# A change to a kernel

A Trainium2 kernel in raw Bass for eight cores. Each change is traced through the code before it is run; then its result is given, and at the end why.

## The inputs

The reference program's inputs, by name, type and shape, before any split over the cores:

~~~text
L0_attn_x: float32 [8, 2048, 1024]
L0_attn_Wq: float32 [1024, 1024]
L0_attn_Wk: float32 [1024, 1024]
L0_attn_Wv: float32 [1024, 1024]
L0_attn_Wo: float32 [1024, 1024]
L0_ffn_cn_w1: float32 [1024, 1024]
L0_ffn_cn_b1: float32 [1024]
L0_ffn_cn_w2: float32 [1024, 512]
L0_ffn_cn_b2: float32 [512]
L0_ffn_cn_w3: float32 [512, 256]
L0_ffn_cn_b3: float32 [256]
L0_ffn_cn_w4: float32 [256, 1]
L0_ffn_cn_b4: float32 [1]
L0_ffn_gc_w1: float32 [1024, 512]
L0_ffn_gc_b1: float32 [512]
L0_ffn_gc_w2: float32 [512, 256]
L0_ffn_gc_b2: float32 [256]
L0_ffn_gc_w3: float32 [256, 1]
L0_ffn_gc_b3: float32 [1]
L0_ffn_adaptive_range: float32 [1]
~~~

## The kernel

This version passes the check below. Parts that the changes do not touch are left out, as marked.

~~~python
import numpy as np
import concourse.bass as bass
import concourse.mybir as mybir
from concourse.bass_utils import run_bass_kernel_spmd
from contextlib import ExitStack
F32 = mybir.dt.float32
F16 = mybir.dt.float16
AF = mybir.ActivationFunctionType
ALU = mybir.AluOpType
AX = mybir.AxisListType
S = 2048
D = 1024
NCH = 8
NTT = 16
NKT = 16
QT = 512
NQT = 4
FT = 256
NF = S // FT
NCY = 3 * NF
NG = NCH * NQT
BATCH = 3
RING = 8
DEN_SCALE = 2048.0
LN_EPS = 1e-5
ATT_EPS = 1e-6
LN_GROUPS = [(0, 2), (2, 4), (4, 8), (8, 12), (12, 16)]
WARM = 32
FILL = [(0, 10), (10, 18), (18, 24)]
QK_AHEAD = 13
QK_FILL = [[2, 1, 3], [2, 1, 3], [0, 0, 0]]
QK_LAST = [[2, 1, 3], [2, 1, 3], [2, 2, 0]]
KV = [1, 5, 10]
def build_nc():
    nc = bass.Bass("TRN2", target_bir_lowering=False)
    x_h = nc.dram_tensor("x", [S, D], F32, kind="ExternalInput")
    wqT = nc.dram_tensor("wqT", [D, D], F32, kind="ExternalInput")
    wkT = nc.dram_tensor("wkT", [D, D], F32, kind="ExternalInput")
    wvT = nc.dram_tensor("wvT", [D, D], F32, kind="ExternalInput")
    woT = nc.dram_tensor("woT", [D, D], F32, kind="ExternalInput")
    w1_h = nc.dram_tensor("w1", [D, D], F32, kind="ExternalInput")
    w2_h = nc.dram_tensor("w2", [D, 512], F32, kind="ExternalInput")
    w3_h = nc.dram_tensor("w3", [512, 256], F32, kind="ExternalInput")
    gw1_h = nc.dram_tensor("gw1", [D, 512], F32, kind="ExternalInput")
    gw2_h = nc.dram_tensor("gw2", [512, 256], F32, kind="ExternalInput")
    ident_s = nc.dram_tensor("ident", [128, 128], F32, kind="ExternalInput")
    bias_s = nc.dram_tensor("bias", [128, 20], F32, kind="ExternalInput")
    sc3_s = nc.dram_tensor("sc3", [1, 3], F32, kind="ExternalInput")
    w4gc_s = nc.dram_tensor("w4gc", [128, 4], F32, kind="ExternalInput")
    out_h = nc.dram_tensor("out", [S, D], F32, kind="ExternalOutput")
    qk_d = nc.dram_tensor("qk_d", [2 * NCH, 128, 2 * S], F16, kind="Internal")
    v_d = nc.dram_tensor("v_d", [S, D], F32, kind="Internal")
    with ExitStack() as ctx:
        def sbt(name, shape, dt=F32):
            return ctx.enter_context(nc.sbuf_tensor(name, shape, dt))
        def sem(name):
            return ctx.enter_context(nc.semaphore(name))
        A = sbt("slotA", [128, 16384])
        B = sbt("slotB", [128, 16384])
        C = sbt("slotC", [128, 16384])
        A16 = A.bitcast(F16)
        B16 = B.bitcast(F16)
        C16 = C.bitcast(F16)
        wblk = [sbt("wblk0", [128, 1024]), sbt("wblk1", [128, 1024])]
        co = sbt("co", [128, 6 * FT])
        ident = sbt("identb", [128, 128])
        bias = sbt("biasb", [128, 20])
        sc3 = sbt("sc3b", [128, 3])
        w4gc = sbt("w4gcb", [128, 4])
        ones16 = sbt("ones16", [128, 64], F16)
        small = sbt("small", [128, 240])
        ps = [ctx.enter_context(nc.psum_tensor(f"sc{i}", [128, 1024], F32)) for i in range(3)]
        acc_b = ctx.enter_context(nc.psum_tensor("accp", [128, 512], F32))
        den_b = ctx.enter_context(nc.psum_tensor("denp", [128, 512], F32))
        bank = [ps[i // 2][:, (i % 2) * 512:(i % 2) * 512 + 512] for i in range(6)]
        bank += [acc_b[:, :], den_b[:, :]]
        acc = [acc_b, den_b]
        th, ka, kb, km, al, be = (co[:, i * FT:(i + 1) * FT] for i in range(6))
        x_in = [sem(f"x_in{r}") for r in range(8)]
        ident_in = sem("ident_in")
        const_in = sem("const_in")
        w1_in = [sem("w1_in0"), sem("w1_in1")]
        w2_in = sem("w2_in")
        w3_in = sem("w3_in")
        gw_in = sem("gw_in")
# ... lines 86 to 93 left out
        out_st = [sem("out_st0"), sem("out_st1")]
        ms_done = sem("ms_done")
        bn_done = sem("bn_done")
        ag_done = sem("ag_done")
# ... lines 98 to 129 left out
        wvh_done = sem("wvh_done")
        wvl_done = sem("wvl_done")
        vprj_done = sem("vprj_done")
        va_done = sem("va_done")
        wbh_done = sem("wbh_done")
        wbl_done = sem("wbl_done")
        prj_done = sem("prj_done")
        qkhi_done = sem("qkhi_done")
        qklo_done = sem("qklo_done")
        wos_done = sem("wos_done")
        sc_done = sem("sc_done")
        sig_done = sem("sig_done")
        av_done = sem("av_done")
        asum_done = sem("asum_done")
        raw_done = sem("raw_done")
        dhi_done = sem("dhi_done")
        dlo_done = sem("dlo_done")
        den_done = sem("den_done")
        rcp_done = sem("rcp_done")
        nrm_done = sem("nrm_done")
        ahi_done = sem("ahi_done")
        alo_done = sem("alo_done")
        wo_done = sem("wo_done")
        res_done = sem("res_done")
        tw_done = sem("tw_done")
        oadd_done = sem("oadd_done")
        block = ctx.enter_context(nc.Block())
        xn_hi = A16[:, 0:16384]
        xn_lo = A16[:, 16384:32768]
        xhv = xn_hi.rearrange("p (c t) -> p c t", c=NCH)
        xlv = xn_lo.rearrange("p (c t) -> p c t", c=NCH)
        wo_hi = A16[:, 0:8192]
        wo_lo = A16[:, 8192:16384]
        xre = [A[:, 8192 + r * 1024: 9216 + r * 1024] for r in range(2)]
        rest = [A[:, 10240 + r * 1024: 11264 + r * 1024] for r in range(2)]
        outt = [A[:, 12288 + r * 1024: 13312 + r * 1024] for r in range(2)]
        asum = [A[:, 14336 + r * 1024: 15360 + r * 1024] for r in range(2)]
        den_hi = co.bitcast(F16)[:, 2048:3072]
        den_lo = A16[:, 22528:23552]
        raw = co[:, 0:512]
        recip = co[:, 512:1024]
        x_sb = [B[:, r * 1024:(r + 1) * 1024] for r in range(8)]
        w1_st = [[B[:, r * 2048 + e * 1024: r * 2048 + (e + 1) * 1024] for e in range(2)] for r in range(2)]
        gw1_sb = B[:, 4096:8192]
        w3_st = B[:, 4096:5120]
        gw2_sb = co[:, 0:1024]
        xnt = [B[:, 8192 + r * 1024: 9216 + r * 1024] for r in range(2)]
        axn = B[:, 10240:11264]
        tmp = axn
        vst = [B[:, 11264 + r * 512: 11776 + r * 512] for r in range(4)]
        w16 = [(B16[:, o:o + 1024], B16[:, o + 1024:o + 2048]) for o in (26624, 28672)]
        qkst = [B16[:, 30720:31744], B16[:, 31744:32768]]
        u_sb = B[:, 0:2048]
        v_uv = B[:, 2048:4096]
# ... lines 184 to 221 left out
        def sums_upto(i):
            return (i // NKT) * 15 + max(i % NKT, 1)
        def batch_of(n):
            return (n * NKT + NKT - 1) // BATCH
        def ln_group(t):
            return [t < hi for _, hi in LN_GROUPS].index(True)
        def x_tile(t):
            return bass.AP(x_h, t * 128 * 1024, [[1024, 128], [1, 1024]])
        def rows(src, kc, n):
            return bass.AP(src, kc * 128 * n, [[n, 128], [1, n]])
        def chunks(src, nk, n):
            return bass.AP(src, 0, [[n, 128], [128 * n, nk], [1, n]])
        def v_cols(i):
            return bass.AP(wvT, (i % 2) * 512 * D + (i // 2) * 512, [[D, 128], [128 * D, 4], [1, 512]])
        def qk_fill(f, c, k):
            tile = QK_FILL if f + 1 < NF else QK_LAST
            flat = tile[0] + tile[1] + tile[2]
            ahead = 2 * QK_AHEAD + 2 + f * sum(QK_FILL[0] + QK_FILL[1] + QK_FILL[2])
            lo = ahead + sum(flat[:3 * c + k])
            return lo, lo + flat[3 * c + k]
        def qk_ends(f, c, gaps):
            lo, hi = qk_fill(f, c, gaps[0])[0], qk_fill(f, c, gaps[-1])[1]
            return range(lo // 2, hi // 2)
        def qk_store(g):
            return bass.AP(qk_d, (g // 4) * 128 * 2 * S + (g % 4) * QT, [[2 * S, 128], [S, 2], [1, QT]])
        def qk_rows(n):
            return bass.AP(qk_d, n * 128 * 2 * S, [[2 * S, 128], [1, 2 * S]])
        def v_pair(pair):
            return bass.AP(v_d, pair * 128, [[D, 128], [128 * D, NKT], [1, 128]])
        def pair_cols(src, pair):
            return bass.AP(src, pair * 128, [[D, 128], [128 * D, 8], [1, 128]])
        def two(a):
            return a.unsqueeze(1).broadcast_to([128, 2, FT])
        def as2(a):
            return a.rearrange("p (c t) -> p c t", c=2)
        @block.sync
        def _(sp):
# ... lines 259 to 299 left out
            def pair_loads(pair):
                r = pair % 2
                sp.dma_start(q_hl[r], qk_rows(2 * pair)).then_inc(qkv_in[r], 16)
                sp.dma_start(k_hl[r], qk_rows(2 * pair + 1)).then_inc(qkv_in[r], 16)
                sp.dma_start(v_sb[r].rearrange("p (t o) -> p t o", t=NKT),
                             v_pair(pair)).then_inc(qkv_in[r], 16)
            for g in range(8 * NCH):
# ... lines 307 to 324 left out
                if g + 1 == qk_fill(NF - 1, 0, 0)[0] // 2:
# ... lines 326 to 331 left out
                    pair_loads(1)
            sp.wait_ge(prj_done, 8 * NCH)
            for kc in range(6):
                if kc >= 2:
                    sp.wait_ge(wos_done, 2 * (kc - 1))
                sp.dma_start(xre[kc % 2], rows(woT, kc, D)).then_inc(wo_in[kc % 2], 16)
            for r in range(2):
                sp.wait_ge(qk_st[r], 16 * 4 * NCH)
            for pair in range(2, NCH):
                sp.wait_ge(sc_done, 64 * (pair - 1))
# ... lines 342 to 364 left out
        def _(pool):
            pool.wait_ge(xnt_done, 2)
            pool.tensor_tensor(axn, xnt[0], xnt[1], ALU.add).then_inc(axn_done, 1)
            for t in range(2, NTT):
                pool.wait_ge(xnt_done, t + 1)
                pool.wait_ge(axn_done, t - 1)
                pool.tensor_tensor(axn, axn, xnt[t % 2], ALU.add).then_inc(axn_done, 1)
        @block.tensor
        def _(pe):
            def transposes(t):
                pe.wait_ge(xnt_done, t + 1)
                if t >= 2:
                    pe.wait_ge(xlo_done, t - 1)
                for c in range(NCH):
                    tp = pe.transpose(ps[t % 2][:, c * 128:(c + 1) * 128],
                                      xnt[t % 2][:, c * 128:(c + 1) * 128], ident[:, :])
                tp.then_inc(xtp_done, 1)
# ... lines 382 to 398 left out
            def queries_keys(lo, hi, f=None):
                for hh in range(lo, hi):
# ... lines 401 to 419 left out
                    if part == 1:
                        mm.then_inc(prj_done, 1)
            def layer1(f, lo, hi):
                for u in range(lo, hi):
# ... lines 424 to 462 left out
            pe.wait_ge(axn_done, 15)
            pe.wait_ge(ms_done, 3)
            pe.wait_ge(va_done, 2 * NTT - 1)
            for c in range(NCH):
# ... lines 467 to 497 left out
            for f in range(NF):
                for c in range(3):
# ... lines 500 to 519 left out
                    queries_keys(*qk_fill(f, c, 0), f)
                    if c == 2 and f + 1 < NF:
                        layer1(f + 1, *FILL[0])
                    for kc in range(4):
# ... lines 524 to 526 left out
                        for oc in range(2):
# ... lines 528 to 532 left out
                            if kc == 3:
                                mm.then_inc(c3_done, 1)
                    if c == 0 and f > 0:
                        pe.wait_ge(kv_done, 10 * f)
                        for h in range(2):
                            hs = slice(h * 128, (h + 1) * 128)
                            pe.matmul(bank[7][:, 2 * h:2 * h + 1], km[0:1, hs], one[0:1, :],
                                      start=True, stop=True)
                            mm = pe.matmul(bank[7][:, 2 * h + 1:2 * h + 2], ka[0:1, hs], one[0:1, :],
                                           start=True, stop=True)
                        mm.then_inc(abt_done, 1)
                    queries_keys(*qk_fill(f, c, 1), f)
                    if c == 2 and f + 1 < NF:
                        layer1(f + 1, *FILL[1])
                    pe.wait_ge(sp_done, 7 * (cy + 1))
# ... lines 548 to 555 left out
                    queries_keys(*qk_fill(f, c, 2), f)
                    if c == 2 and f + 1 < NF:
                        layer1(f + 1, *FILL[2])
            def score_step(i):
                kt, qc, pair = i % NKT, (i // NKT) % NQT, i // 64
                q, k = q_hl[pair % 2], k_hl[pair % 2]
                b = ps[i % 3]
# ... lines 563 to 566 left out
                else:
                    pe.wait_ge(qklo_done, 8 * NCH - 2 + 2 * min(i, 1))
                kh, kl = slice(kt * 128, (kt + 1) * 128), slice(S + kt * 128, S + (kt + 1) * 128)
                qh, ql = slice(qc * QT, (qc + 1) * QT), slice(S + qc * QT, S + (qc + 1) * QT)
                pe.matmul(b[:, 0:512], k[0:64, kh], q[0:64, qh], start=True, stop=False)
                pe.matmul(b[:, 512:1024], k[64:128, kh], q[64:128, qh], start=True, stop=False)
                pe.matmul(b[:, 0:512], k[0:64, kl], q[0:64, qh], start=False, stop=False)
                pe.matmul(b[:, 512:1024], k[64:128, kl], q[64:128, qh], start=False, stop=False)
                pe.matmul(b[:, 0:512], k[0:64, kh], q[0:64, ql], start=False, stop=True)
                pe.matmul(b[:, 512:1024], k[64:128, kh], q[64:128, ql],
                          start=False, stop=True).then_inc(sc_done, 1)
            def value_step(i):
                kt, n, pair = i % NKT, i // NKT, i // 64
                v, w, b = v_sb[pair % 2], sig[i % RING], acc[n % 2]
                pe.wait_ge(sig_done, i + 1)
                if kt == 0 and n == 1:
                    pe.wait_ge(ab_done, NF)
                elif kt == 0 and n > 1:
                    pe.wait_ge(rcp_done, n - 1)
                pe.matmul(b[0:64, :], v[:, kt * 128: kt * 128 + 64], w[:, 0:512],
                          start=(kt == 0), stop=(kt == NKT - 1))
                pe.matmul(b[64:128, :], v[:, kt * 128 + 64: kt * 128 + 128], w[:, 512:1024],
                          start=(kt == 0), stop=(kt == NKT - 1)).then_inc(av_done, 1)
            def denominators(n):
                pe.wait_ge(dlo_done, n + 1)
                pe.wait_ge(raw_done, n + 1)
                b = acc[n % 2]
                pe.matmul(b[0:64, :], ones16[:, :], den_hi[:, 0:512], start=True, stop=False)
                pe.matmul(b[64:128, :], ones16[:, :], den_hi[:, 512:1024], start=True, stop=False)
                pe.matmul(b[0:64, :], ones16[:, :], den_lo[:, 0:512], start=False, stop=True)
                pe.matmul(b[64:128, :], ones16[:, :], den_lo[:, 512:1024],
                          start=False, stop=True).then_inc(den_done, 1)
            steps = NG * NKT
            ended = 0
            for b in range((steps + BATCH - 1) // BATCH + 1):
                for i in range(b * BATCH, min((b + 1) * BATCH, steps)):
                    score_step(i)
                if b == 1:
                    pe.wait_ge(kv_done, 10 * NF)
                    for h in range(2):
                        hs = slice(h * 128, (h + 1) * 128)
                        pe.matmul(bank[7][:, 2 * h:2 * h + 1], km[0:1, hs], one[0:1, :],
                                  start=True, stop=True)
                        mm = pe.matmul(bank[7][:, 2 * h + 1:2 * h + 2], ka[0:1, hs], one[0:1, :],
                                       start=True, stop=True)
                    mm.then_inc(abt_done, 1)
                for i in range(max(b - 1, 0) * BATCH, min(b * BATCH, steps)):
                    value_step(i)
                if ended < NG and b - 1 == batch_of(ended) + 2:
                    denominators(ended)
                    ended += 1
            pe.wait_ge(wos_done, 16)
            pe.wait_ge(sig_done, NG * NKT)
            for t in range(NTT):
                if t == 1:
                    denominators(NG - 1)
                if t >= 3:
                    pe.wait_ge(oadd_done, t - 2)
                pe.wait_ge(alo_done, 29 + t // 4)
                for h in range(2):
                    for kc in range(NCH):
                        o = kc * S + t * 128
                        w = kc * 1024 + h * 512
                        b = bank[2 * (t % 3) + h]
                        pe.matmul(b, at_hi[:, o:o + 128], wo_hi[:, w:w + 512],
                                  start=(kc == 0), stop=False)
                        pe.matmul(b, at_hi[:, o:o + 128], wo_lo[:, w:w + 512],
                                  start=False, stop=False)
                        mm = pe.matmul(b, at_lo[:, o:o + 128], wo_hi[:, w:w + 512],
                                       start=False, stop=(kc == NCH - 1))
                    if h == 1 or t == NTT - 1:
                        mm.then_inc(wo_done, 1)
        @block.vector
        def _(dve):
            dve.memset(ones16[:, :], 1.0 / DEN_SCALE).then_inc(ms_done, 1)
            dve.memset(inv_s, 1.0 / S).then_inc(ms_done, 1)
            dve.memset(one, 1.0).then_inc(ms_done, 1)
            def stats(t):
                g = ln_group(t)
                r = t - LN_GROUPS[g][0]
                dve.wait_ge(x_in[t % 8], 16 * (t // 8 + 1))
                for h in range(2):
                    dve.bn_stats(bnst[:, r * 12 + h * 6: r * 12 + h * 6 + 6],
                                 x_sb[t % 8][:, h * 512:(h + 1) * 512]).then_inc(bn_done, 1)
                dve.wait_ge(bn_done, 2 * (t + 1))
                if g > 0 and r == 0:
                    dve.wait_ge(lnv, 7 * g)
                dve.bn_aggr(mv[:, 2 * r:2 * r + 2], bnst[:, r * 12:(r + 1) * 12]).then_inc(ag_done, 1)
            def scales(g):
                lo, hi = LN_GROUPS[g]
                gs, k = slice(lo, hi), hi - lo
                ve, r0, lt = ve4[:, 0:k], r04[:, 0:k], lt4[:, 0:k]
                dve.wait_ge(ag_done, hi)
                dve.tensor_scalar(ve, mvv[:, 0:k, 1], LN_EPS, None, ALU.add).then_inc(lnv, 1)
                dve.wait_ge(std_done, g + 1)
                dve.reciprocal(r0, std4[:, 0:k]).then_inc(lnv, 1)
                dve.wait_ge(lnv, 7 * g + 2)
                dve.tensor_tensor(lt, r0, r0, ALU.mult).then_inc(lnv, 1)
                dve.wait_ge(lnv, 7 * g + 3)
                dve.tensor_tensor(lt, lt, ve, ALU.mult).then_inc(lnv, 1)
                dve.wait_ge(lnv, 7 * g + 4)
                dve.tensor_scalar(lt, lt, -0.5, 1.5, ALU.mult, ALU.add).then_inc(lnv, 1)
                dve.wait_ge(lnv, 7 * g + 5)
                dve.tensor_tensor(rstd[:, gs], r0, lt, ALU.mult).then_inc(lnv, 1)
                dve.wait_ge(lnv, 7 * g + 6)
                dve.scalar_tensor_tensor(nmr[:, gs], mvv[:, 0:k, 0], -1.0, rstd[:, gs],
                                         ALU.mult, ALU.mult).then_inc(lnv, 1)
            def low_half(t):
                ts_ = slice(t * 128, (t + 1) * 128)
                dve.wait_ge(xhi_done, t + 1)
                dve.tensor_tensor(xlv[:, :, ts_], ps[t % 2].ap().rearrange("p (c t) -> p c t", c=NCH),
                                  xhv[:, :, ts_], ALU.subtract).then_inc(xlo_done, 1)
            def value_weights(i):
                h, ks = i // 4, slice((i % 4) * 1024, (i % 4 + 1) * 1024)
                dve.wait_ge(wvh_done, i + 1)
                dve.tensor_tensor(wv_lo[h][:, ks], wv_st[h][:, ks], wv_hi[h][:, ks],
                                  ALU.subtract).then_inc(wvl_done, 1)
            stats(0)
            stats(1)
            scales(0)
            stats(2)
            stats(3)
            low_half(0)
            scales(1)
            for i in range(4):
                value_weights(i)
            for t in range(4, NTT):
                stats(t)
                if t % 4 == 3:
                    scales(ln_group(t))
                if t > 4:
                    low_half(t - 4)
            for t in range(NTT - 4, NTT):
                low_half(t)
                if t < NTT - 2:
                    value_weights(2 * (t - (NTT - 4)) + 4)
                    value_weights(2 * (t - (NTT - 4)) + 5)
            dve.wait_ge(w2_in, 16)
            dve.wait_ge(wvl_done, 8)
            dve.tensor_copy(w2_hl[0], w2_st).then_inc(w2s_done, 1)
            dve.wait_ge(w2s_done, 1)
            dve.tensor_tensor(w2_hl[1], w2_st, w2_hl[0], ALU.subtract).then_inc(w2s_done, 1)
            def low_weights(n):
                dve.wait_ge(wbh_done, n + 1)
                dve.tensor_tensor(w16[n % 2][1], wblk[n % 2][:, :], w16[n % 2][0],
                                  ALU.subtract).then_inc(wbl_done, 1)
            def low_results(g):
                st = qkst[g % 2]
                dve.wait_ge(qkhi_done, g + 1)
                dve.tensor_tensor(st[:, QT:2 * QT], bank[g % 4], st[:, 0:QT],
                                  ALU.subtract).then_inc(qklo_done, 1)
                if g % 4 == 0 and g // 4 + 1 < 2 * NCH:
                    low_weights(g // 4 + 1)
            def combine(j):
# ... lines 721 to 730 left out
                dve.tensor_copy(m_hi[0][j], wa).then_inc(mspl_done, 1)
                dve.tensor_tensor(tmp, wc, wa, ALU.subtract if first else ALU.add).then_inc(mtmp_done, 1)
                dve.wait_ge(mspl_done, 6 * j + 1)
                dve.tensor_tensor(m_lo[0][j], wa, m_hi[0][j], ALU.subtract).then_inc(mspl_done, 1)
                dve.wait_ge(mspl_done, 6 * j + 2)
                dve.wait_ge(mtmp_done, 2 * j + 1)
                if first:
                    dve.scalar_tensor_tensor(wa, wa, -1.0, wc, ALU.mult,
                                             ALU.subtract).then_inc(mtmp_done, 1)
                else:
                    dve.tensor_tensor(wa, wc, wa, ALU.subtract).then_inc(mtmp_done, 1)
                for m, src in ((1, tmp), (2, wa)):
                    if m == 2:
                        dve.wait_ge(mtmp_done, 2 * j + 2)
                    dve.tensor_copy(m_hi[m][j], src).then_inc(mspl_done, 1)
                    dve.wait_ge(mspl_done, 6 * j + 2 * m + 1)
                    dve.tensor_tensor(m_lo[m][j], src, m_hi[m][j], ALU.subtract).then_inc(mspl_done, 1)
            def net_tables():
                dve.wait_ge(const_in, 48)
                for r in range(4):
                    dve.wait_ge(v_st[r], 16 * 8)
                for kc in range(2):
                    dve.tensor_copy(w3g_rep[:, kc * 128:(kc + 1) * 128],
                                    w4gc[:, 2 + kc:3 + kc].broadcast_to([128, 128])).then_inc(rep_done, 1)
                dve.tensor_scalar(b4h, sc3[:, 0:1], 0.5, None, ALU.mult).then_inc(rep_done, 1)
                dve.tensor_scalar(gb3h, sc3[:, 1:2], 0.5, None, ALU.mult).then_inc(rep_done, 1)
                dve.tensor_scalar(coef_a, sc3[:, 2:3], 0.3, None, ALU.mult).then_inc(rep_done, 1)
                dve.tensor_scalar(coef_t, sc3[:, 2:3], 0.7, None, ALU.mult).then_inc(rep_done, 1)
            def late_weights():
                dve.wait_ge(w3_in, 16)
                dve.tensor_copy(w3_hl[0], w3_st).then_inc(w2s_done, 1)
                dve.wait_ge(w2s_done, 3)
                dve.tensor_tensor(w3_hl[1], w3_st, w3_hl[0], ALU.subtract).then_inc(w2s_done, 1)
                w4 = w4gc[:, 0:2].unsqueeze(2).broadcast_to([128, 2, 128])
                w4h = w4_hl[0].rearrange("p (c o) -> p c o", c=2)
                dve.tensor_copy(w4h, w4).then_inc(w2s_done, 1)
                dve.wait_ge(w2s_done, 5)
                dve.tensor_tensor(w4_hl[1].rearrange("p (c o) -> p c o", c=2), w4, w4h,
                                  ALU.subtract).then_inc(w2s_done, 1)
            def sums(f):
                fs = slice(f * FT, (f + 1) * FT)
# ... lines 772 to 780 left out
                dve.tensor_tensor(t4[:, 2:4, :], xhv[:, 2:4, fs], xhv[:, 6:8, fs],
                                  ALU.subtract).then_inc(s1t_done, 1)
                dve.wait_ge(s1t_done, k + 1)
                dve.tensor_tensor(t4[:, 0:2, :], t4[:, 0:2, :], xlv[:, 0:2, fs],
# ... lines 785 to 792 left out
                dve.tensor_tensor(t4[:, 2:4, :], t4[:, 2:4, :], xlv[:, 6:8, fs],
                                  ALU.subtract).then_inc(s1t_done, 1)
            def sums_split(f):
                dve.wait_ge(s1t_done, 6 * (f + 1))
                if f > 0:
                    dve.wait_ge(a_done, 24 * (f - 1) + 22)
                else:
                    dve.wait_ge(axn_done, 15)
                dve.tensor_copy(s1_hl[0], tmp).then_inc(s1_done, 1)
                dve.wait_ge(s1_done, 2 * f + 1)
                dve.tensor_tensor(s1_hl[1], tmp, s1_hl[0], ALU.subtract).then_inc(s1_done, 1)
            def adds(f, lo, hi):
                for u in range(lo, hi):
# ... lines 806 to 818 left out
            def split(pc, dst, o):
                cy, k = pc // 7, pc % 7
                dve.wait_ge(ge_done, 14 * cy + 2 * (k + 1))
                dve.tensor_tensor(dst[1][:, o:o + 512], gring[pc % 3], dst[0][:, o:o + 512],
                                  ALU.subtract).then_inc(sp_done, 1)
            def mix(f, c, q):
                pc = 7 * (3 * f + c) + q
# ... lines 826 to 833 left out
                if c == 1:
                    dve.tensor_tensor(dst, v, two(ka), ALU.mult).then_inc(mixt_done, 1)
                    dve.wait_ge(mixt_done, n + 1)
                    dve.tensor_tensor(dst, dst, u, ALU.add).then_inc(mix_done, 1)
                else:
# ... lines 839 to 841 left out
                    else:
                        dve.wait_ge(s1_done, 2 * min(f + 2, NF))
                    dve.tensor_tensor(dst, v, two(be), ALU.mult).then_inc(mixt_done, 1)
                    dve.tensor_tensor(part, u, two(al), ALU.mult).then_inc(mixt_done, 1)
                    dve.wait_ge(mixt_done, n + 2)
                    dve.tensor_tensor(dst, dst, part, ALU.add).then_inc(mix_done, 1)
            def couple(f, c):
# ... lines 849 to 857 left out
                elif c == 1:
                    dve.tensor_scalar(kb, th, coef_a, coef_b, ALU.mult,
                                      ALU.add).then_inc(kv_done, 1)
                    dve.wait_ge(kv_done, k + 1)
                    dve.tensor_tensor(km, ka, kb, ALU.mult).then_inc(kv_done, 1)
                    dve.tensor_tensor(be, ka, kb, ALU.add).then_inc(kv_done, 1)
                    dve.wait_ge(kv_done, k + 2)
                    dve.tensor_scalar(al, km, -1.0, 1.0, ALU.mult,
                                      ALU.add).then_inc(kv_done, 1)
                else:
                    dve.tensor_scalar(kb, th, coef_a, coef_b, ALU.mult,
                                      ALU.add).then_inc(kv_done, 1)
                    dve.wait_ge(kv_done, k + 1)
                    dve.tensor_tensor(km, kb, be, ALU.mult).then_inc(kv_done, 1)
                    dve.tensor_tensor(ka, kb, al, ALU.mult).then_inc(kv_done, 1)
                    dve.wait_ge(kv_done, k + 2)
                    dve.tensor_tensor(km, al, km,
                                      ALU.subtract).then_inc(kv_done, 1)
                    dve.wait_ge(kv_done, k + 3)
                    dve.tensor_tensor(ka, be, ka, ALU.add).then_inc(kv_done, 1)
# ... lines 878 to 890 left out
            dve.wait_ge(rep_done, 6)
            dve.tensor_tensor(coef_b, coef_t, thg, ALU.mult).then_inc(gcoef_done, 1)
            dve.wait_ge(gcoef_done, 1)
            dve.tensor_scalar(coef_b, coef_b, 0.1, None, ALU.add).then_inc(gcoef_done, 1)
# ... lines 895 to 937 left out
            def scale_tables():
                dve.wait_ge(ab_done, NF)
                dve.tensor_tensor(s_x, abv[:, :, 0], rstd, ALU.mult).then_inc(fin_done, 1)
                dve.tensor_tensor(s_t, abv[:, :, 1], rstd, ALU.mult).then_inc(fin_done, 1)
                dve.tensor_tensor(b_p, abv[:, :, 0], abv[:, :, 1], ALU.add).then_inc(fin_done, 1)
                dve.tensor_tensor(b_m, abv[:, :, 0], abv[:, :, 1], ALU.subtract).then_inc(fin_done, 1)
                dve.wait_ge(fin_done, 4)
                dve.tensor_scalar(s_x, s_x, 1.0, None, ALU.add).then_inc(fin_done, 1)
                dve.tensor_scalar(s_tn, s_t, -1.0, None, ALU.mult).then_inc(fin_done, 1)
                dve.tensor_tensor(b_p, b_p, nmr, ALU.mult).then_inc(fin_done, 1)
                dve.tensor_tensor(b_m, b_m, nmr, ALU.mult).then_inc(fin_done, 1)
            def split_wo(kc):
                ks = slice(kc * 1024, (kc + 1) * 1024)
                dve.wait_ge(wo_in[kc % 2], 16 * (kc // 2 + 1))
                dve.tensor_copy(wo_hi[:, ks], xre[kc % 2]).then_inc(wos_done, 1)
                dve.wait_ge(wos_done, 2 * kc + 1)
                dve.tensor_tensor(wo_lo[:, ks], xre[kc % 2], wo_hi[:, ks],
                                  ALU.subtract).then_inc(wos_done, 1)
            def normalise(n):
                dve.wait_ge(den_done, n + 1)
                dve.reciprocal(recip, acc[n % 2][:, :]).then_inc(rcp_done, 1)
                dve.wait_ge(rcp_done, n + 1)
                dve.wait_ge(raw_done, n + 1)
                dve.tensor_tensor(recip, raw, recip, ALU.mult).then_inc(nrm_done, 1)
                o = (n // NQT) * S + (n % NQT) * QT
                dve.wait_ge(nrm_done, n + 1)
                dve.tensor_copy(at_hi[:, o:o + QT], recip).then_inc(ahi_done, 1)
                dve.wait_ge(ahi_done, n + 1)
                dve.tensor_tensor(at_lo[:, o:o + QT], recip, at_hi[:, o:o + QT],
                                  ALU.subtract).then_inc(alo_done, 1)
            def low_sums(n):
                dve.wait_ge(dhi_done, n + 1)
                dve.scalar_tensor_tensor(den_lo, asum[n % 2], DEN_SCALE, den_hi,
                                         ALU.mult, ALU.subtract).then_inc(dlo_done, 1)
            dve.wait_ge(prj_done, 8 * NCH)
            for n in range(NG):
                part = asum[n % 2]
                for kt in range(1, NKT):
                    i = n * NKT + kt
                    dve.wait_ge(sig_done, i + 1)
                    if kt == 1:
                        dve.scalar_tensor_tensor(part, sig[(i - 1) % RING], ATT_EPS / 128.0, sig[i % RING],
                                                 ALU.add, ALU.add).then_inc(asum_done, 1)
                    else:
                        dve.wait_ge(asum_done, n * 15 + kt - 1)
                        dve.tensor_tensor(part, part, sig[i % RING], ALU.add).then_inc(asum_done, 1)
                    if kt == 4 and n > 0:
                        low_sums(n - 1)
                    if kt == 10 and n > 0:
                        normalise(n - 1)
                if n == 0:
                    scale_tables()
                if n < 8:
                    split_wo(n)
            low_sums(NG - 1)
            normalise(NG - 1)
            for t in range(NTT):
                r = t % 2
                dve.wait_ge(res_done, 2 * (t + 1))
                for k, (dst, src, s) in enumerate(((0, 2, s_t), (3, 1, s_t), (1, 3, s_tn), (2, 0, s_tn))):
                    dve.scalar_tensor_tensor(rest[r][:, dst * 256:(dst + 1) * 256],
                                             xre[r][:, src * 256:(src + 1) * 256], s[:, t:t + 1],
                                             rest[r][:, dst * 256:(dst + 1) * 256],
                                             ALU.mult, ALU.add).then_inc(tw_done, 1)
                dve.wait_ge(tw_done, 4 * (t + 1))
                dve.wait_ge(wo_done, t + 1)
                if t >= 2:
                    dve.wait_ge(out_st[r], 16 * (t // 2))
                if t + 1 < NTT:
                    dve.tensor_tensor(outt[r], ps[t % 3][:, :], rest[r], ALU.add).then_inc(oadd_done, 1)
# ... lines 1008 to 1014 left out
        def _(act):
            def normal(t):
                act.wait_ge(x_in[t % 8], 16 * (t // 8 + 1))
                act.wait_ge(lnv, 7 * (ln_group(t) + 1))
                if t >= 2:
                    act.wait_ge(xtp_done, t - 1)
                    act.wait_ge(axn_done, max(t - 2, 1))
                act.activation(xnt[t % 2], x_sb[t % 8], AF.Identity, bias=nmr[:, t:t + 1],
                               scale=rstd[:, t:t + 1]).then_inc(xnt_done, 1)
            def high_half(t):
                ts_ = slice(t * 128, (t + 1) * 128)
                act.wait_ge(xtp_done, t + 1)
                act.copy(xhv[:, :, ts_],
                         ps[t % 2].ap().rearrange("p (c t) -> p c t", c=NCH)).then_inc(xhi_done, 1)
            def deviations(g):
                act.wait_ge(lnv, 7 * g + 1)
                k = LN_GROUPS[g][1] - LN_GROUPS[g][0]
                act.activation(std4[:, 0:k], ve4[:, 0:k], AF.Sqrt).then_inc(std_done, 1)
            def value_weights(i):
                h, ks = i // 4, slice((i % 4) * 1024, (i % 4 + 1) * 1024)
                act.wait_ge(wv_in[i // 2], 16)
                act.copy(wv_hi[h][:, ks], wv_st[h][:, ks]).then_inc(wvh_done, 1)
            def values_out(i):
                act.wait_ge(vprj_done, i + 1)
                if i >= 4:
                    act.wait_ge(v_st[i % 4], 16 * (i // 4))
                act.copy(vst[i % 4], bank[4 + i % 4]).then_inc(va_done, 1)
            def high_weights(n):
                act.wait_ge(blk_in[n % 2], 16 * (n // 2 + 1))
                if n >= 2:
                    act.wait_ge(prj_done, 4 * (n - 1))
                act.copy(w16[n % 2][0], wblk[n % 2][:, :]).then_inc(wbh_done, 1)
            def high_results(g):
                act.wait_ge(prj_done, g + 1)
                if g >= 2:
                    act.wait_ge(qk_st[g % 2], 16 * (g // 2))
                act.copy(qkst[g % 2][:, 0:QT], bank[g % 4]).then_inc(qkhi_done, 1)
                if g % 4 == 0 and g // 4 + 1 < 2 * NCH:
                    high_weights(g // 4 + 1)
            act.wait_ge(ms_done, 3)
            act.activation(thg, one, AF.Sqrt)
            deviations(0)
            normal(0)
            normal(1)
            high_half(0)
            deviations(1)
            for i in range(4):
                value_weights(i)
            for t in range(NTT):
                if t + 2 < NTT:
                    if t % 4 == 2:
                        deviations(ln_group(t + 2))
                    normal(t + 2)
                if t + 1 < NTT:
                    high_half(t + 1)
                if t in (10, 11):
                    value_weights(2 * t - 16)
                    value_weights(2 * t - 15)
                values_out(t)
            high_weights(0)
            for t in range(NTT):
                values_out(NTT + t)
            def p1_copies(f, lo, hi):
                for u in range(lo, hi):
                    if u % 3 == 0:
                        k = 8 * f + u // 3
                        act.wait_ge(a_done, 24 * f + u + 1)
                        if k >= 2:
                            act.wait_ge(uv_done, 2 * (k - 1))
                        act.copy(p1sb[k % 2], bank[u % 4][:, 0:FT]).then_inc(p1c_done, 1)
            def gelu_pair(cy, k):
                pc = 7 * cy + k
                f, c = cy // 3, cy % 3
                for e in range(2):
# ... lines 1089 to 1113 left out
                    else:
                        hi, o = g3_hl[0], e * FT
                    if cy > 0 and e == 0:
                        if k < 4:
                            act.wait_ge(c2_done, 4 * cy)
# ... lines 1119 to 1124 left out
            def ab_copy(f):
                act.wait_ge(abt_done, f + 1)
                act.copy(ab[:, 4 * f:4 * f + 4], bank[7][:, 0:4]).then_inc(ab_done, 1)
# ... lines 1128 to 1143 left out
            act.wait_ge(rep_done, 6)
            act.activation(thg, bank[7][:, 0:1], AF.Tanh, bias=gb3h, scale=0.5).then_inc(gact_done, 1)
            p1_copies(0, 0, 24)
            for r in range(4):
# ... lines 1148 to 1151 left out
            for f in range(NF):
                for c in range(3):
# ... lines 1154 to 1157 left out
                    for g in qk_ends(f, c, [0]):
                        high_results(g)
                    if c == 2 and more:
                        p1_copies(f + 1, *FILL[0])
                    gelu_pair(cy, 6)
                    if c == 0 and f > 0:
                        ab_copy(f - 1)
                    if c == 2 and more:
                        p1_copies(f + 1, *FILL[1])
                        for k in range(3):
                            gelu_pair(cy + 1, k)
                    if c == 2 and not more:
                        for g in qk_ends(f, c, [1, 2]):
                            high_results(g)
                    act.wait_ge(c4_done, cy + 1)
                    if cy > 0:
                        act.wait_ge(kv_done, 10 * ((cy - 1) // 3) + KV[(cy - 1) % 3])
                    act.activation(th, bank[6][:, 0:FT], AF.Tanh, bias=b4h, scale=0.5).then_inc(th_done, 1)
                    if c < 2:
                        for k in range(4):
                            gelu_pair(cy + 1, k)
                        for g in qk_ends(f, c, [1, 2]):
                            high_results(g)
                    elif more:
                        p1_copies(f + 1, *FILL[2])
                        gelu_pair(cy + 1, 3)
            def raw_copy(n):
                act.wait_ge(av_done, NKT * (n + 1))
                if n > 0:
                    act.wait_ge(nrm_done, n)
                act.copy(raw, acc[n % 2][:, :]).then_inc(raw_done, 1)
            def high_sums(n):
                act.wait_ge(asum_done, 15 * (n + 1))
                if n > 0:
                    act.wait_ge(den_done, n)
                act.activation(den_hi, asum[n % 2], AF.Identity, scale=DEN_SCALE).then_inc(dhi_done, 1)
            taken = 0
            for i in range(NG * NKT):
                act.wait_ge(sc_done, i + 1)
                if i >= RING:
                    act.wait_ge(av_done, i - RING + 1)
                    act.wait_ge(asum_done, sums_upto(i - RING))
                act.activation(sig[i % RING], ps[i % 3][:, :], AF.Sigmoid, scale=0.125).then_inc(sig_done, 1)
                if i == 2 * BATCH - 1:
                    ab_copy(NF - 1)
                if i % NKT == 5 and i > NKT:
                    high_sums(i // NKT - 1)
                if taken < NG and i == (batch_of(taken) + 2) * BATCH - 1:
                    raw_copy(taken)
                    taken += 1
            high_sums(NG - 1)
            raw_copy(NG - 1)
            act.wait_ge(fin_done, 8)
            for t in range(NTT):
                r = t % 2
                act.wait_ge(xre_in[r], 16 * (t // 2 + 1))
                if t == 1:
                    act.wait_ge(den_done, NG)
                if t >= 2:
                    act.wait_ge(oadd_done, t - 1)
                rv = rest[r].rearrange("p (b n) -> p b n", b=4)
                xv = xre[r].rearrange("p (b n) -> p b n", b=4)
                act.activation(rv[:, 0:4:3, :], xv[:, 0:4:3, :], AF.Identity,
                               bias=b_p[:, t:t + 1], scale=s_x[:, t:t + 1]).then_inc(res_done, 1)
                act.activation(rv[:, 1:3, :], xv[:, 1:3, :], AF.Identity,
                               bias=b_m[:, t:t + 1], scale=s_x[:, t:t + 1]).then_inc(res_done, 1)
    return nc
_NC_CACHE = {}
def _get_nc():
    if "nc" not in _NC_CACHE:
        _NC_CACHE["nc"] = build_nc()
    return _NC_CACHE["nc"]
def _prep_shared(inputs):
    f32 = np.float32
    def g(k):
        return np.asarray(inputs[k], dtype=f32)
    def cols(k, n):
        return np.ascontiguousarray(g(k).reshape(n, 128).T)
# ... lines 1236 to 1254 left out
def kernel(**inputs):
    x = np.asarray(inputs["L0_attn_x"], dtype=np.float32)
    shared = _prep_shared(inputs)
    in_maps = []
    for i in range(8):
        m = dict(shared)
        m["x"] = np.ascontiguousarray(x[i])
        in_maps.append(m)
    nc = _get_nc()
    res = run_bass_kernel_spmd(nc, in_maps, core_ids=list(range(8)))
    return np.stack([np.asarray(res.results[i]["out"]) for i in range(8)], axis=0)
~~~

## The check

Each version is built for the chip and then run in the instruction-level simulator with its race detector on. The run must end, and the outputs must be finite and agree with the reference within bounds. A version can fail by a data race, a semaphore race, a deadlock, NaN or inf, wrong values, a read of memory that it has not written, or a refusal by the build. The simulator fills memory that was never written with NaN and refuses most reads of bytes that still belong to an earlier tile.

## Change 1, to the kernel above

~~~diff
--- before.py
+++ after.py
@@ -21,7 +21,6 @@
 NG = NCH * NQT
 BATCH = 3
 RING = 8
-DEN_SCALE = 2048.0
 LN_EPS = 1e-5
 ATT_EPS = 1e-6
 LN_GROUPS = [(0, 2), (2, 4), (4, 8), (8, 12), (12, 16)]
@@ -67,7 +66,7 @@
         bias = sbt("biasb", [128, 20])
         sc3 = sbt("sc3b", [128, 3])
         w4gc = sbt("w4gcb", [128, 4])
-        ones16 = sbt("ones16", [128, 64], F16)
+        onesk = sbt("onesk", [128, 64])
         small = sbt("small", [128, 240])
         ps = [ctx.enter_context(nc.psum_tensor(f"sc{i}", [128, 1024], F32)) for i in range(3)]
         acc_b = ctx.enter_context(nc.psum_tensor("accp", [128, 512], F32))
@@ -142,8 +141,6 @@
         av_done = sem("av_done")
         asum_done = sem("asum_done")
         raw_done = sem("raw_done")
-        dhi_done = sem("dhi_done")
-        dlo_done = sem("dlo_done")
         den_done = sem("den_done")
         rcp_done = sem("rcp_done")
         nrm_done = sem("nrm_done")
@@ -164,8 +161,6 @@
         rest = [A[:, 10240 + r * 1024: 11264 + r * 1024] for r in range(2)]
         outt = [A[:, 12288 + r * 1024: 13312 + r * 1024] for r in range(2)]
         asum = [A[:, 14336 + r * 1024: 15360 + r * 1024] for r in range(2)]
-        den_hi = co.bitcast(F16)[:, 2048:3072]
-        den_lo = A16[:, 22528:23552]
         raw = co[:, 0:512]
         recip = co[:, 512:1024]
         x_sb = [B[:, r * 1024:(r + 1) * 1024] for r in range(8)]
@@ -588,14 +583,12 @@
                 pe.matmul(b[64:128, :], v[:, kt * 128 + 64: kt * 128 + 128], w[:, 512:1024],
                           start=(kt == 0), stop=(kt == NKT - 1)).then_inc(av_done, 1)
             def denominators(n):
-                pe.wait_ge(dlo_done, n + 1)
+                pe.wait_ge(asum_done, 15 * (n + 1))
                 pe.wait_ge(raw_done, n + 1)
                 b = acc[n % 2]
-                pe.matmul(b[0:64, :], ones16[:, :], den_hi[:, 0:512], start=True, stop=False)
-                pe.matmul(b[64:128, :], ones16[:, :], den_hi[:, 512:1024], start=True, stop=False)
-                pe.matmul(b[0:64, :], ones16[:, :], den_lo[:, 0:512], start=False, stop=True)
-                pe.matmul(b[64:128, :], ones16[:, :], den_lo[:, 512:1024],
-                          start=False, stop=True).then_inc(den_done, 1)
+                pe.matmul(b[0:64, :], onesk[:, :], asum[n % 2][:, 0:512], start=True, stop=True)
+                pe.matmul(b[64:128, :], onesk[:, :], asum[n % 2][:, 512:1024],
+                          start=True, stop=True).then_inc(den_done, 1)
             steps = NG * NKT
             ended = 0
             for b in range((steps + BATCH - 1) // BATCH + 1):
@@ -612,7 +605,7 @@
                     mm.then_inc(abt_done, 1)
                 for i in range(max(b - 1, 0) * BATCH, min(b * BATCH, steps)):
                     value_step(i)
-                if ended < NG and b - 1 == batch_of(ended) + 2:
+                if ended < NG and b - 1 == batch_of(ended) + 1:
                     denominators(ended)
                     ended += 1
             pe.wait_ge(wos_done, 16)
@@ -638,7 +631,7 @@
                         mm.then_inc(wo_done, 1)
         @block.vector
         def _(dve):
-            dve.memset(ones16[:, :], 1.0 / DEN_SCALE).then_inc(ms_done, 1)
+            dve.memset(onesk[:, :], 1.0).then_inc(ms_done, 1)
             dve.memset(inv_s, 1.0 / S).then_inc(ms_done, 1)
             dve.memset(one, 1.0).then_inc(ms_done, 1)
             def stats(t):
@@ -686,21 +679,22 @@
             scales(0)
             stats(2)
             stats(3)
+            scales(1)
             low_half(0)
-            scales(1)
             for i in range(4):
                 value_weights(i)
+            low_half(1)
             for t in range(4, NTT):
                 stats(t)
                 if t % 4 == 3:
                     scales(ln_group(t))
                 if t > 4:
-                    low_half(t - 4)
-            for t in range(NTT - 4, NTT):
-                low_half(t)
-                if t < NTT - 2:
-                    value_weights(2 * (t - (NTT - 4)) + 4)
-                    value_weights(2 * (t - (NTT - 4)) + 5)
+                    low_half(t - 3)
+            for i in range(4, 8):
+                if i % 2 == 0:
+                    low_half(NTT - 5 + i // 2)
+                value_weights(i)
+            low_half(NTT - 1)
             dve.wait_ge(w2_in, 16)
             dve.wait_ge(wvl_done, 8)
             dve.tensor_copy(w2_hl[0], w2_st).then_inc(w2s_done, 1)
@@ -965,31 +959,25 @@
                 dve.wait_ge(ahi_done, n + 1)
                 dve.tensor_tensor(at_lo[:, o:o + QT], recip, at_hi[:, o:o + QT],
                                   ALU.subtract).then_inc(alo_done, 1)
-            def low_sums(n):
-                dve.wait_ge(dhi_done, n + 1)
-                dve.scalar_tensor_tensor(den_lo, asum[n % 2], DEN_SCALE, den_hi,
-                                         ALU.mult, ALU.subtract).then_inc(dlo_done, 1)
-            dve.wait_ge(prj_done, 8 * NCH)
             for n in range(NG):
                 part = asum[n % 2]
                 for kt in range(1, NKT):
                     i = n * NKT + kt
                     dve.wait_ge(sig_done, i + 1)
                     if kt == 1:
+                        if n > 1:
+                            dve.wait_ge(den_done, n - 1)
                         dve.scalar_tensor_tensor(part, sig[(i - 1) % RING], ATT_EPS / 128.0, sig[i % RING],
                                                  ALU.add, ALU.add).then_inc(asum_done, 1)
                     else:
                         dve.wait_ge(asum_done, n * 15 + kt - 1)
                         dve.tensor_tensor(part, part, sig[i % RING], ALU.add).then_inc(asum_done, 1)
                     if kt == 4 and n > 0:
-                        low_sums(n - 1)
-                    if kt == 10 and n > 0:
                         normalise(n - 1)
                 if n == 0:
                     scale_tables()
                 if n < 8:
                     split_wo(n)
-            low_sums(NG - 1)
             normalise(NG - 1)
             for t in range(NTT):
                 r = t % 2
@@ -1056,8 +1044,8 @@
             deviations(0)
             normal(0)
             normal(1)
+            deviations(1)
             high_half(0)
-            deviations(1)
             for i in range(4):
                 value_weights(i)
             for t in range(NTT):
@@ -1186,11 +1174,6 @@
                 if n > 0:
                     act.wait_ge(nrm_done, n)
                 act.copy(raw, acc[n % 2][:, :]).then_inc(raw_done, 1)
-            def high_sums(n):
-                act.wait_ge(asum_done, 15 * (n + 1))
-                if n > 0:
-                    act.wait_ge(den_done, n)
-                act.activation(den_hi, asum[n % 2], AF.Identity, scale=DEN_SCALE).then_inc(dhi_done, 1)
             taken = 0
             for i in range(NG * NKT):
                 act.wait_ge(sc_done, i + 1)
@@ -1200,19 +1183,14 @@
                 act.activation(sig[i % RING], ps[i % 3][:, :], AF.Sigmoid, scale=0.125).then_inc(sig_done, 1)
                 if i == 2 * BATCH - 1:
                     ab_copy(NF - 1)
-                if i % NKT == 5 and i > NKT:
-                    high_sums(i // NKT - 1)
                 if taken < NG and i == (batch_of(taken) + 2) * BATCH - 1:
                     raw_copy(taken)
                     taken += 1
-            high_sums(NG - 1)
             raw_copy(NG - 1)
             act.wait_ge(fin_done, 8)
             for t in range(NTT):
                 r = t % 2
                 act.wait_ge(xre_in[r], 16 * (t // 2 + 1))
-                if t == 1:
-                    act.wait_ge(den_done, NG)
                 if t >= 2:
                     act.wait_ge(oadd_done, t - 1)
                 rv = rest[r].rearrange("p (b n) -> p b n", b=4)
~~~

### Trace

1. The hunks in order.
 - `DEN_SCALE` is removed.
 - SBUF tensor `ones16` [128,64] fp16 becomes `onesk` [128,64] fp32.
 - Semaphores `dhi_done` and `dlo_done` go, as do the views `den_hi` (in `co`) and `den_lo` (in slot A).
 - `denominators(n)` now does two fp32 matmuls from `asum[n % 2]` into `acc[n % 2]` and waits on `asum_done`.
 - It is issued one batch earlier (`+ 1`).
 - The memset writes 1.0 to `onesk`.
 - Vector prologue: `scales(1)` moves before `low_half(0)`, `low_half(1)` follows the first value weights, the loop calls `low_half(t - 3)`, and the tail is rewritten.
 - Vector attention: `low_sums` and the `prj_done` wait go, a `den_done` wait is added at kt=1, and `normalise(n - 1)` moves from kt=10 to kt=4.
 - Scalar: `deviations(1)` moves before `high_half(0)`; `high_sums` and the `den_done` wait at t=1 of the tail go.

2. Space. In bytes per partition: slots A, B, C 196608; `wblk` 8192, giving 204800; `co` 6144, giving 210944; `ident` 512, giving 211456; `bias` 80, `sc3` 12, `w4gc` 16, giving 211564; `onesk` 256, giving 211820; `small` 960, giving 212780. The Trainium skill's SBUF page gives 224 KiB less 16 KiB, which is 212992. Rounding each small tensor up to 64 bytes gives 212928. The printed allocations fit.

3. Operands of the new matmuls. `onesk` and `asum` are both fp32 in SBUF, 128 partitions deep; each output is 64 partitions by 512 fp32, one PSUM bank. The halves cover partitions 0–63 and 64–127, so the two `start=True` clears touch different quadrants. `onesk` is written by the first memset, which increments `ms_done`; the tensor queue has `pe.wait_ge(ms_done, 3)` far earlier. The value is equivalent: the old pair scaled by 2048 and by 1/2048, the new one by 1 and 1. These are legal.

4. Can the earlier denominators deadlock? `batch_of(0)` is 15//3 = 5, so the call comes at b=7, after scores 21–23 and values 18–20. It needs `asum_done` 15 and `raw_done` 1. `raw_copy(0)` follows sigmoid 20, which needs `asum_done` at `sums_upto(12)` = 12. Vector reaches `normalise(0)` at n=1, kt=4, that is i=20, after all 15 sums of n=0. For n=1, `batch_of` is 10, the raw copy follows i=35, denominators come at b=12, and `normalise(1)` at i=36 asks for sigmoid 36, whose score is issued before the call. The last call, `denominators(NG - 1)`, sits in the output loop at t=1 and waits for `raw_copy(NG - 1)`, issued after the last sigmoid. No cycle shows here; part of `score_step` is left out.

5. Reuse of `asum`, `raw` and `acc`. At n=2, kt=1, `dve.wait_ge(den_done, n - 1)` asks for 1, so the matmuls of n=0 have read `asum[0]` before it is rewritten. `denominators(n)` overwrites `acc[n % 2]` only after `raw_done` n+1, and `raw_copy(n)` rewrites `raw` only after `nrm_done` n. `value_step` of group n waits `rcp_done` n-1 before reusing the bank. All are closed by those lines.

6. Does dropping `dve.wait_ge(prj_done, 8 * NCH)` expose slot A, where `asum` lies over `xn_lo`? The first sum waits `sig_done` 2, sigmoid 1 waits `sc_done` 2, and score step 1 waits `qklo_done` 64 by `8 * NCH - 2 + 2 * min(i, 1)` if its branch is the printed `else`. Independently, Vector's own `low_results(63)` waits `qkhi_done` 64, which follows Scalar's `prj_done` 64. Each `low_results` increments `qklo_done`, so the chain orders the projections' reads before the sum.

7. The vector prologue, coverage. `low_half` is called for 0, 1, then t=5..15 gives 2..12, then i=4 gives 13, i=6 gives 14, and last 15. Each tile occurs once, ascending. `value_weights` 4..7 occur once. Counts of `xlo_done` and `wvl_done` still reach 16 and 8.

8. The prologue, first group. Vector's `scales(1)` first increments `lnv` to 8, then waits `std_done` 2. Scalar runs `deviations(0)`, `normal(0)`, `normal(1)` (needs `lnv` 7), then `deviations(1)` (needs `lnv` 8). Both proceed, and `lnv` reaches 14. `low_half(0)` waits `xhi_done` 1, supplied by `high_half(0)` immediately after. The swap itself is consistent on both engines.

9. Question: does `low_half(t - 3)` ask for a tile that Scalar produces only after the next group's scales? Scalar's loop by hand:
 - t=0: `normal(2)` (group 1, `lnv` 14), `high_half(1)`, `values_out(0)`.
 - t=1: `normal(3)`, `high_half(2)`, `values_out(1)`.
 - t=2: `t % 4 == 2`, so `deviations(ln_group(4))` = `deviations(2)` first, then `normal(4)`, then `high_half(3)`.

 `deviations(2)` starts with `act.wait_ge(lnv, 7 * g + 1)`, which is 15. `high_half(3)` is the only increment taking `xhi_done` from 3 to 4, and it stands behind that wait on Scalar's stream.

10. Vector's loop by hand:
 - t=4: `stats(4)`; no `low_half`, since `t > 4` is false.
 - t=5: `stats(5)`, `low_half(2)`, which needs `xhi_done` 3, supplied by `high_half(2)` in Scalar's t=1.
 - t=6: `stats(6)`, then `low_half(3)`, whose first line `dve.wait_ge(xhi_done, t + 1)` asks for 4.
 - t=7: `stats(7)`, `scales(2)`, the first line to raise `lnv` past 14.

 Vector holds at `xhi_done` 4, before `scales(2)`. Scalar holds at `lnv` 15, before `high_half(3)`. After `scales(0)` and `scales(1)`, `lnv` is exactly 14, and only `scales` increments it in the printed code. Each wait is satisfied only by an instruction behind the other wait.

11. Could another line break the cycle? The tensor engine supplies `xtp_done` for tile 3 after `xnt_done` 4 and `xlo_done` 2, but that does not issue Scalar's copy. The earlier `deviations(1)` changes nothing for group 2. Before the change, Vector at t=6 ran `low_half(2)`, needing only `xhi_done` 3, then reached `scales(2)` at t=7; `low_half(3)` followed it. The old offset of 4 therefore kept the order open, and the new offset of 3 closes it. The Trainium skill's hang page names an unsatisfiable set of semaphore waits as one cause of a hang, which is this case.

12. Weighing. The attention rewrite closes on its printed lines, and space holds. The vector–scalar cycle at tile 3 and group 2 does not depend on timing: both streams are fixed in program order, and no other printed increment can release either wait. It comes early, before any attention work, with no race or bad value identified before it. The forecast is that the run stops with Vector waiting on `xhi_done` 4 and Scalar on `lnv` 15.

Verdict before the run: it deadlocks (chance of passing: 2 in 100).

### Result

The version deadlocked.

~~~text
DeadlockException: Deadlock detected!
simulate(): machine quiescent with 5 timeline(s) still parked — deadlock:
  Core 0: ACT waits for DVE, DVE waits for ACT.
  Core 0: ACT is stuck at I-19054 (EventSemaphore, just before kernel.py:1020): lnv (Sem139) is 14 and must be >= 15. DVE I-15368 (TensorScalarPtr, kernel.py:653) would add 1, but comes 8 instructions after I-15360, where DVE is stuck; 20 more instructions would add to it.
  Core 0: DVE is stuck at I-15360 (EventSemaphore, just before kernel.py:670): xhi_done (Sem144) is 3 and must be >= 4. ACT I-19062 (TensorCopy, kernel.py:1015) would add 1, but comes 8 instructions after I-19054, where ACT is stuck; 12 more instructions would add to it.
  Core 0: PE is stuck at I-642 (EventSemaphore, just before kernel.py:374): xnt_done (Sem141) is 4 and must be >= 5. ACT I-19060 (Activation, kernel.py:1010) would add 1, but comes 6 instructions after I-19054, where ACT is stuck; 11 more instructions would add to it.
  Core 0: PL is stuck at I-454 (EventSemaphore, just before kernel.py:366): xnt_done (Sem141) is 4 and must be >= 5. ACT I-19060 (Activation, kernel.py:1010) would add 1, but comes 6 instructions after I-19054, where ACT is stuck; 11 more instructions would add to it.
  Core 0: SP is stuck at I-75 (EventSemaphore, just before kernel.py:290): va_done (Sem174) is 2 and must be >= 3. ACT I-19064 (TensorCopy, kernel.py:1029) would add 1, but comes 10 instructions after I-19054, where ACT is stuck; 29 more instructions would add to it.
~~~

## Trying a fix

Steps 9 and 10 found it: ACT's `lnv` 14 of 15 is `deviations(2)`, and DVE's `xhi_done` 3 of 4 is `low_half(3)`. PE, PL and SP wait behind ACT. Copying `high_half(t + 1)` before each group's `deviations` keeps the earlier low halves.

~~~diff
--- before.py
+++ after.py
@@ -1052,7 +1052,8 @@
                 if t + 2 < NTT:
                     if t % 4 == 2:
+                        high_half(t + 1)
                         deviations(ln_group(t + 2))
                     normal(t + 2)
-                if t + 1 < NTT:
+                if t + 1 < NTT and (t % 4 != 2 or t + 2 >= NTT):
                     high_half(t + 1)
                 if t in (10, 11):
~~~

PE already waits in `transposes(4)`, so tile 3 is transposed and `high_half(3)` can run before `deviations(2)`. Tiles 7 and 11 repeat the pattern; tile 15 keeps its copy because of the second condition, so `xhi_done` still reaches 16. The risks are the left-out order of value projections and loads, and an attention fault that the early stop hid. The printed attention waits close, which makes a pass likely. Chance of passing: 85 in 100.

The patched version passed the check.

The run confirms that the patch cures the cycle, on the simulator only, as the patched version was not run on a chip. The change stays whole. Given up is the head start of `normal(4)`, `normal(8)` and `normal(12)` over the copy of the tile before. The words "before each group's `deviations`" above are too wide: the patch puts a copy before three calls, `deviations(2)`, `deviations(3)` and `deviations(4)`, while `deviations(0)` and `deviations(1)` still precede `high_half(0)`. No other printed place needs mending.

## Why change 1 failed

The rule comes from the code: each engine meets its waits in program order, so two waits whose increments lie behind each other never end. Before the change, the offset of 4 in `low_half(t - 4)` protected these lines. A chip would hang too; the Trainium skill's hang page lists unsatisfiable semaphore waits as a cause.

The trace in hindsight. The forecast of the deadlock was right. Step 10, with Scalar's order from step 9, decided it.

Step 4 leaned on `score_step`, partly left out, and step 6 on its `else` branch and on unprinted calls of `low_results`. The deadlock came before attention, so the first run says nothing about those steps. The patched version keeps the fp32 denominators, `onesk` and the dropped `prj_done` wait, so in the simulator the doubts of steps 4 and 6 did not become faults.

To carry over. When a wait moves earlier in one engine's program order, find the increment that it needs on the other engine: that increment must not stand behind a wait that the first engine satisfies only after its own wait. In a loop over groups, check every trip, here above all the one just before each call of `scales`.
